# A change to a kernel

A Trainium2 kernel in raw Bass. Each change is traced through the code before it is run; then its result is given, and at the end why.

## The inputs

From the reference program:

~~~python
kernel_name = 'mk_decoder_postln_d1_seqx_r4_e58c83'
~~~

The reference program's inputs, by name, type and shape:

~~~text
x: float32 [4, 512, 512]
ctx_2048: float32 [4, 1601, 512]
mask_BxS2_bk0: bool [4, 1601]
L0_attn_Wq: float32 [512, 512]
L0_attn_Wk: float32 [512, 512]
L0_attn_Wv: float32 [512, 512]
L0_attn_Wo: float32 [512, 512]
L0_ffn_gate_w: float32 [16, 512]
L0_ffn_expert_bias: float32 [16]
L0_ffn_w_gate: float32 [16, 256, 512]
L0_ffn_w_up: float32 [16, 256, 512]
L0_ffn_w_down: float32 [16, 512, 256]
L0_ffn_sw_gate: float32 [256, 512]
L0_ffn_sw_up: float32 [256, 512]
L0_ffn_sw_down: float32 [512, 256]
~~~

## The kernel

This version passes the check below. Parts that the changes do not touch are left out, as marked.

~~~python
from contextlib import ExitStack
import numpy as np
import concourse.bass as bass
from concourse import mybir
F32 = mybir.dt.float32
F32R = mybir.dt.float32r
BF16 = mybir.dt.bfloat16
U8 = mybir.dt.uint8
U32 = mybir.dt.uint32
I32 = mybir.dt.int32
ALU = mybir.AluOpType
ACT = mybir.ActivationFunctionType
AX = mybir.AxisListType.X
P = 128
B, T, D = 4, 512, 512
NH, HD = 16, 32
M = 1601
E, I, TOPK = 16, 256, 4
EPS = 1e-5
MASKED = -1e30
TT = T // P
NT = B * TT
DC = D // P
IC = I // P
HG = NH * HD // P
# ... lines 26 to 28 left out
MQ = 402
MP = 4 * MQ
MC = -(-M // P)
ML = MP - (MC - 1) * P
MR = M - (MC - 1) * P
# ... lines 34 to 37 left out
def self_attention(nc, sem, rows, xT, x, wqkvT, woT, rope, gather_x1):
    with ExitStack() as ctx:
        def sb(name, shape, dt=F32):
            return ctx.enter_context(nc.sbuf_tensor(name, shape, dt))
# ... lines 42 to 77 left out
        scored, maxed, max_hi, max_lo = sem("scored"), sem("maxed"), sem("max_hi"), sem("max_lo")
# ... lines 79 to 83 left out
        NG = B * HG
        assert HG == TT
# ... lines 86 to 88 left out
        def weight_load(n):
# ... lines 90 to 92 left out
            assert (slot, n) == (1, DC) and HG * GW + HG * D <= 3 * HG * GW
# ... lines 94 to 101 left out
        def groups(body, finish):
            def run(eng):
                for hg in range(HG):
                    body(0, hg, hg == 0, False)
                with eng.Fori(1, B - 1) as b:
                    for hg in range(HG):
                        body(b, hg, False, False)
                for hg in range(HG):
                    body(B - 1, hg, False, hg == HG - 1)
                finish()
            return run
        with nc.Block() as block:
            @block.sync
            def _(sp):
# ... lines 116 to 127 left out
                with sp.Fori(1, B) as b:
# ... lines 129 to 131 left out
            def _(pool):
# ... lines 133 to 141 left out
                nc.gpsimd.affine_select(out=mask_qk[:, :], in_=mask_qk[:, :], compare_op=ALU.is_ge, fill=MASKED,
                                        base=0, pattern=[[-1, P]], channel_multiplier=1).then_inc(const_pool, 1)
                nc.gpsimd.affine_select(out=mask_kq[:, :], in_=mask_kq[:, :], compare_op=ALU.is_ge, fill=MASKED,
                                        base=0, pattern=[[1, P]], channel_multiplier=-1).then_inc(const_pool, 1)
                def lo_x(b):
                    pool.wait_ge(x_hi, b + 1)
                    nc.gpsimd.tensor_tensor(x_sp[:, 1, :, :], x_raw[:, :, :], x_sp[:, 0, :, :].bitcast(F32),
                                            ALU.subtract).then_inc(x_lo, 1)
                def lo_q(g):
                    pool.wait_ge(q_hi, g + 1)
                    src, _, hi, lo = split_places(0)
                    nc.gpsimd.tensor_tensor(lo, src, hi.bitcast(F32), ALU.subtract).then_inc(q_lo, 1)
                def lo_out(g, hg):
                    pool.wait_ge(o_hi, g + 1)
                    nc.gpsimd.tensor_tensor(o_sp[:, 1, hg, :], o_f[:, :], o_sp[:, 0, hg, :].bitcast(F32),
                                            ALU.subtract).then_inc(o_lo, 1)
                def group(b, hg, first, last):
# ... lines 159 to 163 left out
                    if hg == HG - 2 and not (isinstance(b, int) and b == B - 1):
# ... lines 165 to 167 left out
                groups(group, lambda: lo_out(NG - 1, HG - 1))(pool)
            @block.scalar
            def _(act):
# ... lines 171 to 189 left out
                def group(b, hg, first, last):
# ... lines 191 to 215 left out
                    if hg == HG - 2 and not (isinstance(b, int) and b == B - 1):
# ... lines 217 to 225 left out
                groups(group, lambda: hi_out(NG - 1, HG - 1))(act)
            @block.vector
            def _(dve):
# ... lines 229 to 232 left out
                for n in range(W_LOADS):
                    dve.wait_ge(w_hi, n + 1)
                    _, place, hi, lo = weight_load(n)
                    nc.vector.tensor_tensor(lo, place, hi.bitcast(F32), ALU.subtract).then_inc(w_lo, 1)
                def rotate(g):
# ... lines 238 to 240 left out
                    for s in range(2):
                        part = slice(s * QK // 2, (s + 1) * QK // 2)
                        nc.vector.tensor_tensor(qk_cos[:, s, :, :], proj_ps[:, :, part], cos_t[:, :, :],
                                                ALU.mult).then_inc(roped, 1)
                        swapped = proj_ps[:, :, part].rearrange("p t (n two) -> p t n two", two=2)[:, :, :, ::-1]
                        nc.vector.tensor_tensor(qk_sin[:, s, :, :].rearrange("p t (n two) -> p t n two", two=2),
                                                swapped, sin_t[:, :, :].rearrange("p t (n two) -> p t n two", two=2),
                                                ALU.mult).then_inc(roped, 1)
# ... lines 249 to 256 left out
                    nc.vector.tensor_tensor(lo, src, hi.bitcast(F32), ALU.subtract).then_inc(k_lo, 1)
# ... lines 258 to 272 left out
                def finish_out(g):
                    dve.wait_ge(den_inv, g * 3 + 3)
                    nc.vector.tensor_tensor(o_f[:, :], o_ps[:, :], o_f[:, :], ALU.mult).then_inc(o_scaled, 1)
# ... lines 276 to 283 left out
                def group(b, hg, first, last):
# ... lines 285 to 290 left out
                    for qt in range(TT):
                        for h in range(GH):
                            n = qt * GH + h
                            dve.wait_ge(scored, g * GH * TT + n + 1)
# ... lines 295 to 305 left out
                    nc.vector.tensor_scalar(neg_max[:, :, :, 0], row_max[:, :, :], -1.0, None,
                                            ALU.mult).then_inc(max_hi, 1)
                    dve.wait_ge(max_hi, g + 1)
                    nc.vector.scalar_tensor_tensor(neg_max[:, :, :, 1], row_max[:, :, :], -1.0,
                                                   neg_max[:, :, :, 0].bitcast(F32), ALU.mult, ALU.subtract
# ... lines 311 to 319 left out
                def finish():
                    for part in range(3):
                        invert_sums(NG - 1, part)
                    finish_out(NG - 1)
                    add_residual(B - 1)
# ... lines 325 to 329 left out
            def _(pe):
# ... lines 331 to 350 left out
                def scores(g, qt, half):
                    w = (qt + 1) * P
                    for h in range(2 * half, 2 * half + 2):
                        n = qt * GH + h
                        if qt == 0:
                            pe.wait_ge(q_stacked, g * GH + h + 1)
                            pe.wait_ge(k_stacked, g * GH + h + 1)
                        if n >= 2:
                            pe.wait_ge(maxed, g * GH * TT + n - 1)
                        else:
                            pe.wait_ge(exped, g * GH * TT)
                        wide = max(w, 2 * P)
                        nc.tensor.matmul(score_ps[:, n % 2, 0:wide], q_st[0:3 * HD, h, qt * P:w],
                                         k_st[0:3 * HD, h, 0:wide], start=True, stop=False)
                        nc.tensor.matmul(score_ps[:, n % 2, w - P:w], ident_b[:, :], mask_qk[:, :],
                                         start=False, stop=True).then_inc(scored, 1)
# ... lines 367 to 392 left out
                def group(b, hg, first, last):
# ... lines 394 to 411 left out
                    for n in range(2 * TT):
                        scores(g, n // 2, n % 2)
# ... lines 414 to 447 left out
                groups(group, lambda: project_out(B - 1))(pe)
def layer_norm(nc, sem, ctx, rows, name, by_scalar=False):
# ... lines 450 to 455 left out
    rooted, inverted, normed = sem(name + "_rooted"), sem(name + "_inverted"), sem(name + "_normed")
# ... lines 457 to 459 left out
    def aggregate(dve, b):
        if b == 0:
            nc.vector.memset(eps[:, :], EPS).then_inc(eps_set, 1)
        for t in range(b * TT, b * TT + TT):
            dve.wait_ge(gathered, t + 1)
            nc.vector.bn_aggr(mean_var[:, t, :], stats[:, t, :]).then_inc(aggregated, 1)
    def root(act, b):
        mine = slice(b * TT, b * TT + TT)
        act.wait_ge(eps_set, 1)
        act.wait_ge(aggregated, b * TT + TT)
        nc.scalar.activation(rstd[:, mine], mean_var[:, mine, 1], ACT.Sqrt, bias=eps[:, 0:1]).then_inc(rooted, 1)
    def normalise(dve, b):
        mine = slice(b * TT, b * TT + TT)
        dve.wait_ge(aggregated, b * TT + TT)
        nc.vector.tensor_scalar(half_v[:, mine], mean_var[:, mine, 1], EPS, -0.5, ALU.add, ALU.mult
                                ).then_inc(inverted, 1)
        dve.wait_ge(rooted, b + 1)
        nc.vector.reciprocal(rstd[:, mine], rstd[:, mine]).then_inc(inverted, 1)
        for n in range(2):
            dve.wait_ge(inverted, b * 5 + 2 + n)
            nc.vector.tensor_tensor(half_v[:, mine], half_v[:, mine], rstd[:, mine], ALU.mult).then_inc(inverted, 1)
        dve.wait_ge(inverted, b * 5 + 4)
        nc.vector.scalar_tensor_tensor(rstd[:, mine], half_v[:, mine], 1.5, rstd[:, mine], ALU.add, ALU.mult
                                       ).then_inc(inverted, 1)
        dve.wait_ge(inverted, b * 5 + 5)
        if by_scalar:
            nc.vector.scalar_tensor_tensor(half_v[:, mine], mean_var[:, mine, 0], -1.0, rstd[:, mine],
                                           ALU.mult, ALU.mult).then_inc(shifted, 1)
            return
        for t in range(b * TT, b * TT + TT):
            nc.vector.tensor_scalar(rows[:, t, :], rows[:, t, :], mean_var[:, t, 0:1], rstd[:, t:t + 1],
                                    ALU.subtract, ALU.mult).then_inc(normed, 1)
    def root_and_scale(act, b):
        root(act, b)
        act.wait_ge(shifted, b + 1)
        for t in range(b * TT, b * TT + TT):
            nc.scalar.activation(rows[:, t, :], rows[:, t, :], ACT.Identity, bias=half_v[:, t:t + 1],
                                 scale=rstd[:, t:t + 1]).then_inc(normed, 1)
    return gather, aggregate, root_and_scale if by_scalar else root, normalise, normed
def cross_attention(nc, sem, rows, x1_norm, ctxT, ctx_rows, mask, gather_x2):
    with ExitStack() as ctx:
        def sb(name, shape, dt=F32):
            return ctx.enter_context(nc.sbuf_tensor(name, shape, dt))
        _, aggregate, root, normalise, normed = x1_norm
        RING = 3
        raw = sb("raw", [P, RING, M])
        ct = sb("ct", [P, 2, DC, MP], F32R)
        cr = sb("cr", [P, 2, MC, D], F32R)
        x1_t = sb("x1_t", [P, 2, DC, T], F32R)
        mask_u8 = sb("mask_u8", [1, MP], U8)
        mask_bias = sb("mask_bias", [1, 2, MP], BF16)
        any_kept = sb("any_kept", [1, 1])
        weigh = sb("weigh", [P, MP])
# ... lines 513 to 521 left out
        raw_in = [sem(f"c_raw_in{slot}") for slot in range(RING)]
        mask_in = sem("c_mask_in")
        consts, zeroed = sem("c_consts"), sem("c_zeroed")
        raw_hi = sem("c_raw_hi")
        raw_lo_v, raw_lo_p = sem("c_raw_lo_v"), sem("c_raw_lo_p")
        bias_set, any_found, kept_done = sem("c_bias_set"), sem("c_any_found"), sem("c_kept_done")
        scored, maxed, exped, inverted = sem("c_scored"), sem("c_maxed"), sem("c_exped"), sem("c_inverted")
        turned, hi_done, lo_done = sem("c_turned"), sem("c_hi_done"), sem("c_lo_done")
        read_out, written = sem("c_read_out"), sem("c_written")
        SCALE = float(D) ** -0.5
        GR = M // D
        row_groups = [(c, min(c + GR, MC - 1)) for c in range(0, MC - 1, GR)] + [(MC - 1, MC)]
        LOADS = DC + len(row_groups)
# ... lines 535 to 541 stand in the diff
            if t + TT < NT:
                turns.append(("x", t + TT))
        place_in_turns = {what: k for k, what in enumerate(turns)}
        def places(n):
            if n < DC:
                return raw[:, n % RING, 0:M], ct[:, 0, n, 0:M], ct[:, 1, n, 0:M]
            c0, c1 = row_groups[n - DC]
            k = P if c1 < MC else MR
            return (raw[0:k, n % RING, 0:(c1 - c0) * D],
                    *(cr[0:k, part, c0:c1, :].rearrange("p c d -> p (c d)") for part in range(2)))
# ... lines 552 to 562 stand in the diff
                cols = slice(what[1] % TT * P, (what[1] % TT + 1) * P)
                return bank.rearrange("p (c q) -> p c q", c=DC), *(x1_t[:, part, :, cols] for part in range(2))
            c0, c1 = TG[what[2]]
            k = P if c1 < MC else ML
            return (bank[0:k, 0:(c1 - c0) * P],
                    *(weigh_t[0:k, part, c0:c1, :].rearrange("p c q -> p (c q)") for part in range(2)))
        with nc.Block() as block:
            @block.sync
            def _(sp):
                def load(b, n):
                    dst = places(n)[0]
                    if n < DC:
                        sp.dma_start(dst, ctxT[b, :, n, :]).then_inc(raw_in[n % RING], 16)
                    elif n < LOADS - 1:
                        c0, c1 = row_groups[n - DC]
                        sp.dma_start(dst.rearrange("p (c d) -> p c d", d=D),
                                     ctx_rows[b, c0 * P:c1 * P, :].rearrange("(c p) d -> p c d", p=P)
# ... lines 580 to 607 stand in the diff
                        nc.gpsimd.tensor_tensor(lo, src, hi.bitcast(F32), ALU.subtract).then_inc(raw_lo_p, 1)
            @block.scalar
            def _(act):
                def hi_context(b, n):
                    act.wait_ge(raw_in[n % RING], loaded(b, n))
                    if n < DC:
                        act.wait_ge(scored, b * TT)
                    else:
                        act.wait_ge(read_out, b * TT)
                    src, hi, _ = places(n)
                    nc.scalar.activation(hi, src, ACT.Copy).then_inc(raw_hi, 1)
                def hi_turned(what):
                    act.wait_ge(turned, place_in_turns[what] + 1)
                    if what[0] == "w":
                        act.wait_ge(read_out, what[1])
                    elif what[1] >= TT:
                        act.wait_ge(scored, what[1] - TT + 1)
                    src, hi, _ = turned_place(what)
                    nc.scalar.activation(hi, src, ACT.Copy).then_inc(hi_done, 1)
                def exponentials(n):
                    qt = n % TT
                    act.wait_ge(maxed, n * 2 + 2)
                    if n >= 1:
                        act.wait_ge(turned, place_in_turns["w", n - 1, NG - 1] + 1)
# ... lines 632 to 634 left out
                def tile(n):
                    b, qt = n // TT, n % TT
                    if qt == 0:
                        hi_context(b, DC)
                        hi_context(b, DC + 1)
                    hi_turned(("w", n, 0))
                    hi_turned(("w", n, 1))
                    if qt == 0:
                        hi_context(b, DC + 2)
                    hi_turned(("w", n, 2))
                    if qt == 0:
                        hi_context(b, DC + 3)
                    hi_turned(("w", n, 3))
                    if qt == 0:
                        hi_context(b, DC + 4)
                    if n + TT < NT:
                        hi_turned(("x", n + TT))
                    if qt == TT - 2 and b + 1 < B:
                        hi_context(b + 1, 0)
                    if n + 1 < NT:
                        exponentials(n + 1)
# ... lines 656 to 669 stand in the diff
            @block.vector
            def _(dve):
                def lo_context(b, n):
                    src, hi, lo = places(n)
                    dve.wait_ge(raw_hi, b * LOADS + n + 1)
                    nc.vector.tensor_tensor(lo, src, hi.bitcast(F32), ALU.subtract).then_inc(raw_lo_v, 1)
                def lo_turned(what):
                    dve.wait_ge(hi_done, place_in_turns[what] + 1)
                    src, hi, lo = turned_place(what)
# ... lines 679 to 693 stand in the diff
                    if qt == 0:
                        nc.vector.tensor_copy(kept[:, :], score_ps[:, 0, MQ:MQ + 1]).then_inc(kept_done, 1)
                    nc.vector.tensor_reduce(stat[:, qt % 2, 0:1], score_ps[:, :, 0:MQ],
                                            mybir.AxisListType.XY, ALU.max).then_inc(maxed, 1)
                    dve.wait_ge(maxed, n * 2 + 1)
                    nc.vector.tensor_scalar(stat[:, qt % 2, 1:2], stat[:, qt % 2, 0:1], 0.1 * MASKED, -SCALE,
                                            ALU.max, ALU.mult).then_inc(maxed, 1)
                def invert(n):
# ... lines 702 to 709 left out
                    nc.vector.tensor_tensor(stat[:, qt % 2, 3:4], stat[:, qt % 2, 3:4], kept[:, :],
                                            ALU.mult).then_inc(inverted, 1)
                def write(n):
# ... lines 713 to 715 left out
                    nc.vector.scalar_tensor_tensor(row, out_ps[:, n % 2, :], stat[:, n % 2, 3:4], row,
                                                   ALU.mult, ALU.add).then_inc(written, 1)
                    dve.wait_ge(written, n + 1)
                    gather_x2(n)
                def tile(n):
# ... lines 721 to 724 left out
                    if qt == 0:
                        lo_context(b, DC)
                        lo_context(b, DC + 1)
                    lo_turned(("w", n, 0))
                    lo_turned(("w", n, 1))
                    if qt == 0:
                        lo_context(b, DC + 2)
                    lo_turned(("w", n, 2))
                    if qt == 0:
                        lo_context(b, DC + 3)
                    lo_turned(("w", n, 3))
                    if n + 1 < NT:
                        maximum(n + 1)
                    if qt == 0:
                        lo_context(b, DC + 4)
                    if n + TT < NT:
# ... lines 741 to 768 stand in the diff
                write(NT - 1)
            @block.tensor
            def _(pe):
                def turn(what):
                    k = place_in_turns[what]
                    if k >= 2:
# ... lines 775 to 781 stand in the diff
                    else:
                        c0, c1 = TG[what[2]]
                        pe.wait_ge(exped, what[1] + 1)
                        for c in range(c0, c1):
                            rest = P if c < MC - 1 else ML
                            mm = nc.tensor.transpose(turn_ps[0:rest, k % 2, (c - c0) * P:(c - c0 + 1) * P],
                                                     weigh[:, c * P:c * P + rest], ident[:, :])
                    mm.then_inc(turned, 1)
                def scores(n, behind):
                    b, qt = n // TT, n % TT
                    pe.wait_ge(exped, n)
                    pe.wait_ge(lo_done, place_in_turns["x", n] + 1)
                    if qt == 0:
                        pe.wait_ge(any_found, b + 1)
                        pe.wait_ge(bias_set, b + 1)
                        nc.tensor.matmul(score_ps[:, 0, MQ:MQ + 1], ones_f[:, :], any_kept[:, :], start=True,
                                         stop=True)
                    if qt == 1:
                        pe.wait_ge(kept_done, b + 1)
                    for f in range(4):
                        nc.tensor.matmul(score_ps[:, f, 0:MQ], ones_b[:, :], mask_bias[:, b % 2, f * MQ:(f + 1) * MQ],
                                         start=True, stop=False)
                    for c in range(DC):
                        if qt == 0:
                            pe.wait_ge(*split(b, c))
                        for xs, cs in PASSES:
                            for f in range(4):
                                mm = nc.tensor.matmul(score_ps[:, f, 0:MQ], x1_t[:, xs, c, qt * P:(qt + 1) * P],
                                                      ct[:, cs, c, f * MQ:(f + 1) * MQ], start=False,
                                                      stop=(c == DC - 1 and (xs, cs) == PASSES[-1]))
                        if c == DC - 1:
                            mm.then_inc(scored, 1)
                        for what in behind[c]:
                            turn(what)
                def read(n, first, last):
# ... lines 817 to 819 left out
                    for c in range(first, last):
                        k = P if c < MC - 1 else ML
                        pe.wait_ge(lo_done, place_in_turns["w", n, c // 4] + 1)
                        if qt == 0:
                            pe.wait_ge(*split(b, min(DC + c // GR, LOADS - 1)))
                        for m, (ws, cs) in enumerate(PASSES):
                            mm = nc.tensor.matmul(out_ps[:, n % 2, :], weigh_t[0:k, ws, c, :], cr[0:k, cs, c, :],
                                                  start=(c == 0 and m == 0), stop=(c == MC - 1 and m == 2))
# ... lines 828 to 836 stand in the diff
                    read(n, 0, MC)
                turn(("w", NT - 1, 0))
                turn(("w", NT - 1, 1))
                for i, (c0, c1) in enumerate(TG):
                    read(NT - 1, c0, c1)
                    if i + 2 < NG:
                        turn(("w", NT - 1, i + 2))
def route(nc, sem, rows, x2_norm, gate_wT, expert_bias, x2_rows, plan, load_shared, hi_shared):
    slot_of, weight_of, token_at, expert_at = plan
    _, x2_aggregate, x2_root, x2_normalise, x2_normed = x2_norm
    with ExitStack() as ctx:
        def sb(name, shape, dt=F32):
            return ctx.enter_context(nc.sbuf_tensor(name, shape, dt))
        MARKS = 4
        N_TILES = T * B // SLOTS
# ... lines 852 to 867 left out
        assert 2 ** 4 == E
# ... lines 869 to 891 left out
        gate_in, consts = sem("r_gate_in"), sem("r_consts")
# ... lines 893 to 895 left out
        scored, step, ranks = sem("r_scored"), sem("r_step"), sem("r_ranks")
# ... lines 897 to 900 left out
        with nc.Block() as block:
            @block.sync
            def _(sp):
                sp.wait_ge(consts, CONSTS)
# ... lines 905 to 907 left out
                for b in range(B):
# ... lines 909 to 911 left out
                sp.wait_ge(x2_out, B * 16)
            @block.gpsimd
            def _(pool):
                nc.gpsimd.memset(ident[:, :], 1.0).then_inc(consts, 1)
                nc.gpsimd.memset(earlier[:, :], 1.0).then_inc(consts, 1)
                nc.gpsimd.memset(ones_b[:, :], 1.0).then_inc(consts, 1)
                nc.gpsimd.memset(gw[:, :, :], 0.0).then_inc(consts, 1)
                for table, pattern, up in ((count, [[1, P]], 0), (steps_of, [[SLOTS, N_TILES]], 0),
                                           (token_id, [[P, NT]], 1)):
                    nc.gpsimd.iota(table[:, :], pattern=pattern, base=0, channel_multiplier=up,
                                   allow_small_or_imprecise_dtypes=True).then_inc(consts, 1)
                pool.wait_ge(consts, 7)
                nc.gpsimd.affine_select(out=ident[:, :], in_=ident[:, :], compare_op=ALU.is_equal, fill=0.0,
                                        base=0, pattern=[[-1, P]], channel_multiplier=1).then_inc(consts, 1)
                nc.gpsimd.affine_select(out=earlier[:, :], in_=earlier[:, :], compare_op=ALU.is_ge, fill=0.0,
                                        base=-1, pattern=[[1, P]], channel_multiplier=-1).then_inc(consts, 1)
            @block.scalar
            def _(act):
                for b in range(B):
# ... lines 931 to 940 left out
                for b in range(B):
                    if b + 1 < B:
# ... lines 943 to 948 left out
                    nc.scalar.activation(score[:, b * TT:(b + 1) * TT, :],
                                         score_ps[:, :].rearrange("p (t e) -> p t e", e=P)[:, :, 0:E],
                                         ACT.Sigmoid).then_inc(scored, 1)
# ... lines 952 to 961 left out
            def _(dve):
# ... lines 963 to 966 left out
                def choose():
                    dve.wait_ge(scored, B)
# ... lines 969 to 980 left out
                    dve.wait_ge(consts, CONSTS)
# ... lines 982 to 990 left out
                    assert n_step[0] == N_COUNTED
                def weigh():
                    for j in range(TOPK):
                        stepped(nc.vector.tensor_tensor(picked[:, j, :, :], hit[:, j, :, :], score[:, :, :], ALU.mult))
# ... lines 995 to 1002 left out
                    stepped(nc.vector.tensor_tensor(weight_of[:, :, :], weight_of[:, :, :],
                                                    total[:, :].unsqueeze(1).broadcast_to([P, TOPK, NT]), ALU.mult))
                def lay_out():
# ... lines 1006 to 1027 left out
                    stepped(nc.vector.scalar_tensor_tensor(place[:, :, :],
                                                           first[:, 0:E].unsqueeze(1).broadcast_to([P, NT, E]),
                                                           float(SLOTS), ranks_of, ALU.mult, ALU.add))
# ... lines 1031 to 1033 left out
                    for j in range(TOPK):
                        stepped(nc.vector.tensor_tensor(picked[:, j, :, :], hit[:, j, :, :], place[:, :, :], ALU.mult))
# ... lines 1036 to 1055 left out
                for b in range(B):
# ... lines 1057 to 1059 left out
                nc.vector.tensor_tensor(gw_sp[:, 1, :, :], gw[:, :, :], gw_sp[:, 0, :, :].bitcast(F32),
                                        ALU.subtract).then_inc(gw_lo, 1)
                for b in range(B):
                    if b + 1 < B:
                        x2_normalise(dve, b + 1)
                    for c in range(DC):
                        dve.wait_ge(x2_hi, b * DC + c + 1)
                        nc.vector.tensor_tensor(x2_t[:, b % 2, 1, c, :], turn_ps[:, c, :],
                                                x2_t[:, b % 2, 0, c, :].bitcast(F32), ALU.subtract).then_inc(x2_lo, 1)
# ... lines 1069 to 1074 left out
            def _(pe):
                def turn(b, c):
                    if c == 0:
                        pe.wait_ge(x2_normed, b * TT + TT)
                    if b >= 1:
                        pe.wait_ge(x2_lo, (b - 1) * DC + c + 1)
                    for t in range(TT):
                        mm = nc.tensor.transpose(turn_ps[:, c, t * P:(t + 1) * P],
                                                 rows[:, b * TT + t, c * P:(c + 1) * P], ident[:, :])
                    mm.then_inc(turned, 1)
# ... lines 1085 to 1093 left out
                def turn_scores(b):
                    pe.wait_ge(logits_out, b + 1)
                    if b >= 1:
                        pe.wait_ge(scored, b)
# ... lines 1098 to 1120 left out
                pe.wait_ge(consts, CONSTS)
                for c in range(DC):
                    turn(0, c)
                pe.wait_ge(gw_lo, 1)
                for b in range(B):
                    for c in range(DC):
                        logit(b, c)
                        if b + 1 < B:
                            turn(b + 1, c)
# ... lines 1130 to 1133 left out
def routed_experts(nc, sem, w_experts, x2_rows, y_rows, plan, lo_shared):
    _, _, token_at, expert_at = plan
    with ExitStack() as ctx:
        def sb(name, shape, dt=F32):
            return ctx.enter_context(nc.sbuf_tensor(name, shape, dt))
        HALVES = SLOTS // P
        GATE, UP, DOWN = range(3)
        PART = WE // 3
        assert PART == DC * I == IC * D
        w_raw = sb("e_w_raw", [P, 2, 3, PART])
        w_sp = sb("e_w_sp", [P, 2, 3, 2, PART], F32R)
        index = sb("e_index", [P, 2, HALVES], U32)
# ... lines 1146 to 1156 left out
        consts = sem("e_consts")
# ... lines 1158 to 1182 left out
        with nc.Block() as block:
            @block.sync
            def _(sp):
                def load(m, par, part, expert):
                    if past(m, 2):
                        sp.wait_ge(w_lo[part], m - 1)
                        sp.wait_ge(consts, 2)
                    sp.dma_start(w_raw[:, par, part, :],
                                 w_experts[bass.ds(expert, 1), :, part * PART:(part + 1) * PART]
                                 .rearrange("o p n -> p (o n)")).then_inc(w_in[part][par], 16)
# ... lines 1193 to 1195 left out
                def step(n, par):
                    if exists(n + 3):
                        expert = which(n + 3)
                        load(n + 3, 1 - par, GATE, expert)
                        load(n + 3, 1 - par, UP, expert)
                    if exists(n + 2):
                        load(n + 2, par, DOWN, which(n + 2))
                    if exists(n):
                        sp.wait_ge(y_first, n + 1)
                        sp.wait_ge(y_second, n + 1)
                        sp.wait_ge(consts, 2)
# ... lines 1207 to 1209 left out
                sp.wait_ge(consts, 2)
# ... lines 1211 to 1214 left out
            def _(pool):
                nc.gpsimd.memset(ident[:, :], 1.0).then_inc(consts, 1)
                pool.wait_ge(consts, 1)
                nc.gpsimd.affine_select(out=ident[:, :], in_=ident[:, :], compare_op=ALU.is_equal, fill=0.0,
                                        base=0, pattern=[[-1, P]], channel_multiplier=1).then_inc(consts, 1)
                def step(n, par):
                    m, par = n + 3, 1 - par
                    if exists(m):
                        ready = m + 1 if isinstance(m, int) else pool.to_reg(m + 1)
                        pool.wait_ge(consts, 2)
                        pool.wait_ge(indexed, ready)
                        for half in range(HALVES):
                            nc.gpsimd.indirect_dma_start(
                                x_g[:, par, half, :], None, x2_rows,
                                bass.IndirectOffsetOnAxis(ap=index[:, par, half:half + 1], axis=0)
# ... lines 1230 to 1273 left out
            def _(dve):
                def lo_w(m, par, part):
                    dve.wait_ge(w_hi[part], m + 1)
                    nc.vector.tensor_tensor(w_sp[:, par, part, 1, :], w_raw[:, par, part, :],
                                            w_sp[:, par, part, 0, :].bitcast(F32), ALU.subtract
                                            ).then_inc(w_lo[part], 1)
                def step(n, par):
                    if exists(n + 3):
# ... lines 1282 to 1286 left out
                        nc.vector.tensor_scalar(index[:, 1 - par, :], token_at[:, bass.ds(m * HALVES, HALVES)],
                                                1.0, None, ALU.mult).then_inc(indexed, 1)
                    if isinstance(n, int) and n == -AHEAD:
                        lo_shared(dve)
                    if exists(n + 2):
                        lo_w(n + 2, par, GATE)
                        lo_w(n + 2, par, UP)
                        for i in range(2):
                            dve.wait_ge(x_hi, (n + 2) * 2 + i + 1)
                            some = slice(i * DC // 2, (i + 1) * DC // 2)
                            nc.vector.tensor_tensor(x_t[:, par, 1, some, :], turn_ps[:, i, :, :],
                                                    x_t[:, par, 0, some, :].bitcast(F32), ALU.subtract
                                                    ).then_inc(x_lo, 1)
                    if exists(n + 1):
# ... lines 1301 to 1306 left out
                        nc.vector.tensor_tensor(h_f[:, 1 - par, :, :], up_ps[:, 1 - par, :, :], gated[:, 1 - par, :, :],
                                                ALU.mult).then_inc(h_done, 1)
                        dve.wait_ge(h_hi, m + 1)
                        nc.vector.tensor_tensor(h_sp[:, 1 - par, 1, :, :], h_f[:, 1 - par, :, :],
                                                h_sp[:, 1 - par, 0, :, :].bitcast(F32), ALU.subtract
                                                ).then_inc(h_lo, 1)
                    if exists(n):
# ... lines 1314 to 1316 left out
                        nc.vector.tensor_scalar(y[:, par, 1, :], down_ps[:, 1, :], 1.0, None, ALU.mult
# ... lines 1318 to 1320 left out
            def _(pe):
# ... lines 1322 to 1335 left out
                def turn(m, par):
                    for half in range(HALVES):
                        pe.wait_ge(x_in[half][par], times(m, par) * 8)
                    for c in range(DC):
                        i = c // (DC // 2)
                        if c % (DC // 2) == 0 and past(m, 1):
                            pe.wait_ge(x_lo, (m - 1) * 2 + i + 1)
                        for half in range(HALVES):
                            mm = nc.tensor.transpose(turn_ps[:, i, c % (DC // 2), half * P:(half + 1) * P],
                                                     x_g[:, par, half, c * P:(c + 1) * P], ident[:, :])
                        if c % (DC // 2) == DC // 2 - 1:
                            mm.then_inc(x_turned, 1)
# ... lines 1348 to 1360 left out
                def step(n, par):
                    if exists(n + 1):
                        front(n + 1, 1 - par, GATE)
                    if exists(n + 2):
                        turn(n + 2, par)
# ... lines 1366 to 1369 left out
                pe.wait_ge(consts, 2)
                steps(step, pe)
def combine(nc, sem, rows, w_sp, y_rows, plan, out):
    slot_of, weight_of, _, _ = plan
    with ExitStack() as ctx:
        def sb(name, shape, dt=F32):
            return ctx.enter_context(nc.sbuf_tensor(name, shape, dt))
        gather, aggregate, root, normalise, normed = layer_norm(nc, sem, ctx, rows, "norm3", by_scalar=True)
        RING = 4
        PART = WE // 3
        assert PART == DC * I == IC * D
        y_g = sb("y_g", [P, RING, TOPK, D])
# ... lines 1382 to 1390 left out
        consts = sem("s_consts")
# ... lines 1392 to 1395 left out
        y_in = [sem(f"y_in{slot}") for slot in range(RING)]
        added, stored = sem("y_added"), sem("f_stored")
        with nc.Block() as block:
            @block.sync
            def _(sp):
                for b in range(B):
                    sp.wait_ge(normed, (b + 1) * TT)
                    sp.dma_start(out[b].rearrange("(t p) d -> p t d", p=P), rows[:, b * TT:(b + 1) * TT, :]
                                 ).then_inc(stored, 16)
                sp.wait_ge(stored, B * 16)
            @block.gpsimd
            def _(pool):
                nc.gpsimd.memset(ident[:, :], 1.0).then_inc(consts, 1)
                pool.wait_ge(consts, 1)
                nc.gpsimd.affine_select(out=ident[:, :], in_=ident[:, :], compare_op=ALU.is_equal, fill=0.0,
                                        base=0, pattern=[[-1, P]], channel_multiplier=1).then_inc(consts, 1)
                for t in range(NT):
                    for j in range(TOPK):
                        if t >= RING:
                            u = t - RING
                            pool.wait_ge(added, (u - u % 2) * TOPK + 2 * j + u % 2 + 1)
                        nc.gpsimd.indirect_dma_start(
                            y_g[:, t % RING, j, :], None, y_rows,
                            bass.IndirectOffsetOnAxis(ap=slot_of[:, j, t:t + 1], axis=0)
                        ).then_inc(y_in[t % RING], 16)
            @block.scalar
            def _(act):
# ... lines 1423 to 1441 left out
                root(act, 0)
# ... lines 1443 to 1445 left out
                root(act, 1)
                root(act, 2)
                root(act, 3)
            @block.vector
            def _(dve):
                def lo_x2(b, c):
                    dve.wait_ge(x2_hi, b * DC + c + 1)
                    nc.vector.tensor_tensor(x2_t[:, 1, c, b * T:(b + 1) * T], turn_ps[:, c % 2, :],
                                            x2_t[:, 0, c, b * T:(b + 1) * T].bitcast(F32), ALU.subtract
                                            ).then_inc(x2_lo, 1)
                def front(b):
# ... lines 1457 to 1460 left out
                    nc.vector.tensor_tensor(h_f[:, :, :], up_ps[:, :, :], gated[:, :, :], ALU.mult).then_inc(h_done, 1)
                    dve.wait_ge(h_hi, b + 1)
                    nc.vector.tensor_tensor(h_sp[:, b % 2, 1, :, :], h_f[:, :, :],
                                            h_sp[:, b % 2, 0, :, :].bitcast(F32), ALU.subtract).then_inc(h_lo, 1)
                def add_routed(first, last, behind_shared=False):
                    for pair in range(first, last, 2):
                        for j in range(TOPK):
                            for t in (pair, pair + 1):
                                if j == 0:
                                    dve.wait_ge(y_in[t % RING], 16 * TOPK * (t // RING + 1))
# ... lines 1471 to 1474 left out
                                nc.vector.scalar_tensor_tensor(rows[:, t, :], y_g[:, t % RING, j, :],
                                                               weight_of[:, j, t:t + 1], rows[:, t, :],
                                                               ALU.mult, ALU.add).then_inc(added, 1)
# ... lines 1478 to 1486 left out
                def norm(b):
# ... lines 1488 to 1491 left out
                    aggregate(dve, b)
                    normalise(dve, b)
# ... lines 1494 to 1517 left out
            def _(pe):
                def turn(b, c):
                    n = b * DC + c
                    if n >= 2:
                        pe.wait_ge(x2_lo, n - 1)
                    for t in range(TT):
                        mm = nc.tensor.transpose(turn_ps[:, c % 2, t * P:(t + 1) * P],
                                                 rows[:, b * TT + t, c * P:(c + 1) * P], ident[:, :])
                    mm.then_inc(turned, 1)
                def front(b):
                    pe.wait_ge(x2_lo, b * DC + DC)
                    for part, ps, start_at, free, done in ((0, gate_ps, 0, silu_done, gate_done),
                                                           (1, up_ps, PART, h_done, up_done)):
                        if b == 0 and part == 1:
                            for c in range(DC):
                                turn(1, c)
# ... lines 1534 to 1559 left out
                pe.wait_ge(consts, 2)
# ... lines 1561 to 1570 left out
def experts(nc, sem, rows, x2_norm, w_experts, gate_wT, expert_bias, out):
    with ExitStack() as ctx:
# ... lines 1573 to 1585 left out
        def lo_shared(dve):
            dve.wait_ge(shared_hi, 1)
            nc.vector.tensor_tensor(shared_sp[:, 1, :], shared_raw[:, :], shared_sp[:, 0, :].bitcast(F32),
                                    ALU.subtract).then_inc(shared_lo, 1)
# ... lines 1590 to 1594 left out
def decoder_block(nc, xT, x, ctxT, ctx_rows, mask, wqkvT, woT, rope, w_experts, gate_wT, expert_bias, out):
    with ExitStack() as ctx:
        def sem(name):
            return ctx.enter_context(nc.semaphore(name))
        rows = ctx.enter_context(nc.sbuf_tensor("rows", [P, NT, D], F32))
# ... lines 1600 to 1602 left out
        cross_attention(nc, sem, rows, x1_norm, ctxT, ctx_rows, mask, x2_norm[0])
# ... lines 1604 to 1644 left out
~~~

## The check

Each version is built for the chip and then run in the instruction-level simulator with its race detector on. The run must end, and the outputs must be finite and agree with the reference within bounds. A version can fail by a data race, a semaphore race, a deadlock, NaN or inf, wrong values, a read of memory that it has not written, or a refusal by the build. The simulator fills memory that was never written with NaN and refuses most reads of bytes that still belong to an earlier tile. The race detector takes semaphore waits and drains, with what follows from them, as order. Queue order serves between TensorE's matmuls and transposes, except in the row-tile case below; on another engine it does not order a compute instruction's write after an earlier compute instruction's read, whatever the distance. It also counts as data races, when nothing orders them, two engines on one PSUM bank and 32-partition quadrant, reads included; two matmuls from different row tiles of one tiling mode into one bank and quadrant; and two Pool instructions in which different Q7 cores both read or both write the same 16 partitions, the cores being counted from each operand's start partition. A wait on an engine's compute instruction covers its earlier compute instructions. Most reads of SBUF or PSUM bytes last written under another tensor's name are refused, padding included.

## Change 1, to the kernel above

~~~diff
--- before.py
+++ after.py
@@ -535,7 +535,8 @@
         POOL_LOADS = (1, 3)
         TG = [(c, min(c + 4, MC)) for c in range(0, MC, 4)]
         NG = len(TG)
-        assert LOADS % RING == 0 and NG == 4 and LOADS == DC + 5
+        assert LOADS % RING == 0 and NG == 4 and LOADS == DC + 5 and TT == DC
+        LATE_NORMS = {1: 2, TT + 1: 3}
         turns = [("x", t) for t in range(TT)]
         for t in range(NT):
             turns += [("w", t, i) for i in range(NG)]
@@ -552,11 +553,15 @@
         def loaded(b, n):
             return b * (16 * LOADS // RING) + 16 * (n // RING + 1)
         def split(b, n):
-            n, behind = n % LOADS, n // LOADS
-            if n in POOL_LOADS:
-                return raw_lo_p, (b + behind) * len(POOL_LOADS) + POOL_LOADS.index(n) + 1
+            b, n = b + n // LOADS, n % LOADS
+            if by_pool(b, n):
+                return raw_lo_p, (b - 1) * len(POOL_LOADS) + POOL_LOADS.index(n) + 1
+            if b == 0:
+                return raw_lo_v, n + 1
             mine = [m for m in range(LOADS) if m not in POOL_LOADS]
-            return raw_lo_v, (b + behind) * len(mine) + mine.index(n) + 1
+            return raw_lo_v, LOADS + (b - 1) * len(mine) + mine.index(n) + 1
+        def by_pool(b, n):
+            return b >= 1 and n in POOL_LOADS
         def turned_place(what):
             bank = turn_ps[:, place_in_turns[what] % 2, :]
             if what[0] == "x":
@@ -580,28 +585,37 @@
                                      ).then_inc(raw_in[n % RING], 16)
                     else:
                         sp.dma_start(dst, ctx_rows[b, (MC - 1) * P:M, :]).then_inc(raw_in[n % RING], 16)
-                for b in range(B):
+                load(0, 0)
+                sp.dma_start(mask_u8[:, 0:M], mask[0]).then_inc(mask_in, 16)
+                for n in range(1, LOADS):
+                    if n >= RING:
+                        sp.wait_ge(*split(0, n - RING))
+                    load(0, n)
+                for b in range(1, B):
+                    sp.wait_ge(bias_set, b)
+                    sp.wait_ge(any_found, b)
+                    sp.dma_start(mask_u8[:, 0:M], mask[b]).then_inc(mask_in, 16)
                     for n in range(LOADS):
-                        if b >= 1 or n >= RING:
-                            sp.wait_ge(*split(b, n - RING))
+                        sp.wait_ge(*split(b, n - RING))
                         load(b, n)
-                        if n == RING - 1:
-                            if b == 0:
-                                sp.wait_ge(consts, 5)
-                            else:
-                                sp.wait_ge(bias_set, b)
-                                sp.wait_ge(any_found, b)
-                            sp.dma_start(mask_u8[:, 0:M], mask[b]).then_inc(mask_in, 16)
             @block.gpsimd
             def _(pool):
                 nc.gpsimd.memset(ident[:, :], 1.0).then_inc(consts, 1)
                 nc.gpsimd.memset(ones_b[:, :], 1.0).then_inc(consts, 1)
                 nc.gpsimd.memset(ones_f[:, :], 1.0).then_inc(consts, 1)
-                nc.gpsimd.memset(mask_u8[:, :], 0).then_inc(consts, 1)
+                nc.gpsimd.memset(mask_u8[:, M:MP], 0).then_inc(consts, 1)
                 pool.wait_ge(consts, 4)
                 nc.gpsimd.affine_select(out=ident[:, :], in_=ident[:, :], compare_op=ALU.is_equal, fill=0.0,
                                         base=0, pattern=[[-1, P]], channel_multiplier=1).then_inc(consts, 1)
-                for b in range(B):
+                def set_bias(b):
+                    pool.wait_ge(mask_in, b * 16 + 16)
+                    if b >= 2:
+                        pool.wait_ge(scored, (b - 1) * TT)
+                    nc.gpsimd.tensor_scalar(mask_bias[:, b % 2, :], mask_u8[:, :], 1.0, -MASKED, ALU.subtract,
+                                            ALU.mult).then_inc(bias_set, 1)
+                set_bias(0)
+                for b in range(1, B):
+                    set_bias(b)
                     for n in POOL_LOADS:
                         pool.wait_ge(raw_hi, b * LOADS + n + 1)
                         src, hi, lo = places(n)
@@ -656,14 +670,15 @@
                     if qt == TT - 2 and b + 1 < B:
                         for c in range(1, DC):
                             hi_context(b + 1, c)
+                root(act, 0)
                 act.wait_ge(zeroed, 4)
-                for b in range(B):
+                hi_context(0, 0)
+                for c in range(1, DC):
+                    hi_turned(("x", c - 1))
+                    hi_context(0, c)
+                hi_turned(("x", TT - 1))
+                for b in range(1, B):
                     root(act, b)
-                hi_context(0, 0)
-                for t in range(TT):
-                    hi_turned(("x", t))
-                for c in range(1, DC):
-                    hi_context(0, c)
                 exponentials(0)
                 for n in range(NT):
                     tile(n)
@@ -679,15 +694,11 @@
                     nc.vector.tensor_tensor(lo, src, hi.bitcast(F32), ALU.subtract).then_inc(lo_done, 1)
                 def find_any(b):
                     dve.wait_ge(mask_in, b * 16 + 16)
-                    if b >= 1:
+                    if b == 0:
+                        dve.wait_ge(consts, 5)
+                    else:
                         dve.wait_ge(scored, (b - 1) * TT + 1)
                     nc.vector.tensor_reduce(any_kept[:, :], mask_u8[:, :], AX, ALU.max).then_inc(any_found, 1)
-                def set_bias(b):
-                    dve.wait_ge(mask_in, b * 16 + 16)
-                    if b >= 2:
-                        dve.wait_ge(scored, (b - 1) * TT)
-                    nc.vector.tensor_scalar(mask_bias[:, b % 2, :], mask_u8[:, :], 1.0, -MASKED, ALU.subtract,
-                                            ALU.mult).then_inc(bias_set, 1)
                 def maximum(n):
                     qt = n % TT
                     dve.wait_ge(scored, n + 1)
@@ -741,28 +752,30 @@
                         lo_turned(("x", n + TT))
                     if qt == TT - 3 and b + 1 < B:
                         find_any(b + 1)
-                        set_bias(b + 1)
                     if qt == TT - 2 and b + 1 < B:
                         for c in range(DC):
-                            if c not in POOL_LOADS:
+                            if not by_pool(b + 1, c):
                                 lo_context(b + 1, c)
-                for b in range(B):
-                    aggregate(dve, b)
+                    if n in LATE_NORMS:
+                        normalise(dve, LATE_NORMS[n])
+                aggregate(dve, 0)
                 for part in range(2):
                     nc.vector.memset(ct[:, part, :, M:MP].bitcast(F32), 0.0).then_inc(zeroed, 1)
                     nc.vector.memset(cr[:, part, MC - 1, :].bitcast(F32), 0.0).then_inc(zeroed, 1)
+                find_any(0)
+                dve.wait_ge(zeroed, 4)
                 normalise(dve, 0)
-                dve.wait_ge(zeroed, 4)
                 lo_context(0, 0)
-                for t in range(TT):
-                    lo_turned(("x", t))
-                find_any(0)
-                set_bias(0)
-                for c in range(1, DC):
-                    if c not in POOL_LOADS:
-                        lo_context(0, c)
+                lo_turned(("x", 0))
+                lo_context(0, 1)
+                lo_turned(("x", 1))
+                lo_context(0, 2)
+                lo_turned(("x", 2))
+                lo_context(0, 3)
+                lo_turned(("x", 3))
                 for b in range(1, B):
-                    normalise(dve, b)
+                    aggregate(dve, b)
+                normalise(dve, 1)
                 maximum(0)
                 for n in range(NT):
                     tile(n)
@@ -775,7 +788,7 @@
                         pe.wait_ge(lo_done, k - 1)
                     if what[0] == "x":
                         t = what[1]
-                        pe.wait_ge(normed, (t // TT + 1) * TT)
+                        pe.wait_ge(normed, t + 1)
                         for c in range(DC):
                             mm = nc.tensor.transpose(turn_ps[:, k % 2, c * P:(c + 1) * P],
                                                      rows[:, t, c * P:(c + 1) * P], ident[:, :])
@@ -828,9 +841,9 @@
                     if last == MC:
                         mm.then_inc(read_out, 1)
                 pe.wait_ge(consts, 5)
-                for t in range(TT):
-                    turn(("x", t))
-                scores(0, ((), (), (), ()))
+                turn(("x", 0))
+                turn(("x", 1))
+                scores(0, ((("x", 2),), (("x", 3),), (), ()))
                 for n in range(NT - 1):
                     scores(n + 1, ((("w", n, 0), ("w", n, 1)), (("w", n, 2),), (("w", n, 3),),
                                    (("x", n + TT),) if n + TT < NT else ()))
~~~

### Trace

1. The hunks in order.
 - Constants: the assert gains `TT == DC`, and `LATE_NORMS = {1: 2, 5: 3}` appears.
 - `split`: batch 0 is counted wholly on `raw_lo_v`, and `by_pool` is new.
 - SP: the batch 0 mask DMA follows `load(0, 0)` with no wait. Later masks go before each batch's loads.
 - Pool: the `mask_u8` memset shrinks to `M:MP`, `set_bias` moves here, and Pool skips batch 0 splits.
 - ACT: `root(0)` comes first, context and x turns alternate, and roots 1 to 3 follow.
 - DVE: `find_any(0)` waits `consts` 5, `set_bias` is gone, and the prologue is reordered. Norms 2 and 3 sit at the end of tiles 1 and 5.
 - PE: the x turn waits `normed >= t + 1`, and x2 and x3 are turned inside `scores(0)`.

2. Constants. T = 512 and D = 512 give TT = DC = 4. M = 1601 gives MC = 13, GR = 3, five row groups and LOADS = 9. Then 9 % 3 = 0 and NG = 4, so the assert holds.

3. `split` counts. Batch 0 on DVE runs `lo_context(0, 0..3)` in the prologue and 4 to 8 in tile 0, so `raw_lo_v` reaches n+1 for load n, as `return raw_lo_v, n + 1` says. In batch 1 DVE does 0, 2, 4, 5, 6, 7, 8, giving 10, 11, 12, 13, 14, 15, 16. `split(1, 5)` gives 9 + 0 + 3 + 1 = 13, which agrees. `split(2, -3)` normalises to (1, 6), giving 14. `split(1, -3)` gives (0, 6), so 7. Pool's first split is (1, 1), and `(b - 1) * 2 + 0 + 1` is 1. `split(3, 3)` gives 6, the last Pool increment. DVE's loop in tile 2 uses `not by_pool(b + 1, c)` with b+1 >= 1, so it still skips 1 and 3.

4. Does every byte of `mask_u8` have a writer before its first read? The DMA writes 0:1601 and the memset writes 1601:1608, disjoint bytes. Pool reads in `set_bias(0)` after `pool.wait_ge(consts, 4)`, reached only when all four memsets are done (the select comes after that wait), and after `mask_in` 16. DVE reads after `mask_in` 16 and `consts` 5. Both halves are ordered. A one-byte dtype may start at an odd address, as the Trainium skill's SBUF page states.

5. Is the mask overwritten early? `sp.wait_ge(bias_set, b)` and `sp.wait_ge(any_found, b)` precede mask b, so both readers of b-1 have finished. Those readers had also passed their `mask_in` waits, so no later DMA can fill the count of 16 they need.

6. `set_bias` on Pool takes uint8 SBUF input and bf16 SBUF output with immediate scalars, and touches no PSUM. All operands start at partition 0, so the same Q7 core serves them. For `mask_bias[:, b % 2]`, b = 2 waits `scored >= 4`, so scores 0 to 3 have read slot 0. Those scores had waited `bias_set >= 1`, which orders the earlier Pool write too. Batch 3 waits 8, past the readers of slot 1. Batch 1 writes a fresh slot. PE reads only after `bias_set >= b + 1`.

7. `any_kept`: `find_any(b)` waits `scored >= (b-1)*4 + 1`, after the matmul that reads the previous value. This closes.

8. Could the new SP order deadlock? Mask 1 follows `load(0, 8)`, which needs `split(0, 5)` = 6, given by DVE tile 0. `find_any(1)` is in tile 1, which is later. Mask 2 follows `load(1, 8)`, which needs `split(1, 5)` = 13 from tile 4, plus `bias_set` 2 and `any_found` 2. `find_any(2)` is in tile 5. Mask 3 similarly needs tile 8, and its reader is tile 9. Pool's `set_bias(2)` waits for mask 2 after Pool has done (1, 1) and (1, 3), so it holds back nothing that `load(1, n)` needs. `load(1, 4)` waits `raw_lo_p` 1, and Pool reaches that after `set_bias(1)`, whose mask was issued before `load(1, 0)`. No cycle forms.

9. The prologue by hand.
 - DVE does aggregate 0, the memsets, `find_any(0)`, normalise 0, ctx0, x0, ctx1, x1, ctx2, x2, ctx3, x3.
 - ACT does root 0, ctx0, x0, ctx1, x1, ctx2, x2, ctx3, x3, the same order. Thus `raw_hi` rises 1 to 4 for ctx 0 to 3 and `hi_done` rises 1 to 4 for x 0 to 3.
 - PE does x0 and x1, then `scores(0)`. It waits `lo_done` 1, `any_found` 1 and `bias_set` 1, and c = 0 waits `raw_lo_v` 1. Then x2 waits `lo_done >= 1`. At c = 1 `raw_lo_v` 2 is needed, then x3 waits `lo_done >= 2`.
 - At c = 3 `raw_lo_v` 4 needs DVE past x2, which needs PE's x2 turn, already issued at c = 0. At c = 2 the value 3 needs DVE past x1 only.
 - `load(0, 3)` needs `raw_lo_v` 1. ACT's root 0 needs `aggregated` 4 and `eps_set`, both earlier on DVE. Nothing waits in a circle.

10. Do the turn indices match PE's order? It is x0, x1, x2, x3, w(0,0) and so on, the order of `turns`. The bank of x2 is 0, and its earlier content was read by ACT, then by DVE, before `lo_done` 1. During `scores(0)` PE reads columns 0:128 of `x1_t` while ACT and DVE write columns of tiles 1 to 3, which are disjoint. x4 reuses columns 0:128 after `scored >= 1`.

11. Zeroed padding. ACT and DVE both still pass `zeroed` 4 before any context work. PE reaches `ct[..., M:MP]` only after `raw_lo_v` 1, signalled by DVE after its wait. This closes.

12. Batch 0 `ct` low halves for n = 1, 3 now come from DVE, and Pool rewrites them in batch 1. Pool waits `raw_hi >= 11`. ACT signalled that after `scored >= 4`, and PE had waited `raw_lo_v >= 2` before reading. The write after write and the write after read are both ordered. For the raw slot, `load(0, 4)` waits `raw_lo_v` 2, after DVE's read of slot 1. This closes.

13. Norms. `normed` rises once per t in order, since normalise is called for 0, 1, 2, 3, so `normed >= t + 1` means row t is done. x4 to x7 are turned during PE iterations 0 to 3, and normalise 1 is in the prologue. x8 is turned at n = 4, and normalise 2 ends tile 1. x12 is turned at n = 8, and normalise 3 ends tile 5. `inverted` values b*5+k match, and `rooted` reaches 4 from ACT's prologue after `aggregate(1..3)` on DVE. ACT's roots 1 to 3 wait on aggregates that DVE issues right after x3, whose high part ACT has already issued. `maximum(0)` and `exponentials(0)` follow on both.

14. Does the weaker `normed` wait break `write(n)`, which reads row n on DVE after DVE wrote it? The start of `write` is left out. Row n's output on `read_out` follows scores of n, which follow PE's turn of row n, which waited `normed >= n + 1`. So any wait on that output still covers row n. Row n is all that `write(n)` touches.

15. Weighing. Every moved producer keeps a wait before its reader, the counts agree, and no cycle appears. The riskiest access is Pool's `set_bias(0)` read of `mask_u8` with the DMA no longer behind `consts`. It is closed by the disjoint `M:MP` memset with `pool.wait_ge(consts, 4)` and `pool.wait_ge(mask_in, b * 16 + 16)`. The forecast is that the version passes.

Verdict before the run: it passes the check (chance of passing: 90 in 100).

### Result

The version failed with a data race.

~~~text
RaceCondition: Single-core race (core 0)
WRITE(mask_u8) without proper synchronization with prior op WRITE(mask_u8) which is Pool instruction #54, but this WRITE is only synchronized with Pool instructions through #50. The current op is SDMA packets on HWDGE queue of SP (qSPDynamicHW) engines 0 (#13 on engine 0).
The two writes touch different bytes of one aligned 4-byte SBUF block, which the hardware read-modify-writes as a unit.
Prior Instruction I-5756 :  PL Memset out=[dt.uint8@mask_u8_set+1601:[[1608, 1], [1, 7]]] mode=Const constant=0  update:S[c_consts]++1
Current Instruction I-5673 :  SP DMACopy out=[dt.uint8@mask_u8_set:[[1608, 1], [1, 1601]]] in=[dt.uint8@mask_set:[[1, 1], [1, 1601]]] queue=qSPDynamicHW mode=Copy oob_is_err=True cce_op=AluOpType.bypass single_packet=False ant_dge_precooked=True  update:S[c_mask_in]+=16
~~~

## Trying a fix

The message names two unordered writes of mask_u8: Pool #54, the memset of 7 bytes from 1601, and SP's DMA of bytes 0 to 1600. They are disjoint, but 1600 and 1601 share the aligned block 1600 to 1603, which is rewritten as a unit. Change 1 put the first mask DMA behind load(0, 0) without `sp.wait_ge(consts, 5)`; the order reaches only Pool #50. Both readers wait for both writers, which does not order the writers. Narrowing the memset cannot separate them, since M = 1601 is odd. The DMA must wait for the memset. Restoring the wait at the DMA's new place keeps its position; padding after `mask_in` would hold PE's `consts` 5 behind the DMA. Later mask DMAs wait for `bias_set`, signalled by Pool after the memset.

~~~diff
--- before.py
+++ after.py
@@ -587,4 +587,5 @@
                         sp.dma_start(dst, ctx_rows[b, (MC - 1) * P:M, :]).then_inc(raw_in[n % RING], 16)
                 load(0, 0)
+                sp.wait_ge(consts, 5)
                 sp.dma_start(mask_u8[:, 0:M], mask[0]).then_inc(mask_in, 16)
                 for n in range(1, LOADS):
~~~

The fifth `consts` increment comes from the select behind all four memsets, so the DMA now follows the write of byte 1601. Pool needs nothing from SP to reach 5, and its `mask_in` wait stands after the select, so no cycle forms. No count or allocation changes. The remaining risk is a second fault in the reordered prologue or the late norms, hidden by this early stop; their printed waits hold, which makes a pass likely. Chance of passing: 86 in 100.

The patched version passed the check.

The run confirms that the wait orders the two writes; the patched version was not run on a chip. It cures the fault, slightly over-ordered: `consts` 4 already covers all four memsets, and 5 adds the select. It gives up the unheld mask DMA, and `load(0, 1)` onwards queue behind the wait. "The DMA must wait for the memset" is too strong: a memset after `mask_in` also orders them. No other printed place needs mending.

## Why change 1 failed

The deciding rule comes from the message: an engine's write and a DMA's write that share an aligned 4-byte SBUF block need an order even when their bytes differ, since either can put back a stale neighbour. Before the change the memset covered all of `mask_u8`, and SP's wait for `consts` 5 kept the DMA behind it.

By the message's account a chip could lose a mask byte or a padding zero. The Trainium skill's page "DMA: Bandwidth & Descriptors" gives read-modify-write for transfers below 512 B, while this one moves 1601 B; harm on a chip from the 4-byte block rests on the message and was not run.

The trace in hindsight. Step 4 went wrong: "The DMA writes 0:1601 and the memset writes 1601:1608, disjoint bytes." It took disjoint bytes for independent writes and tested only whether both finish before the readers. It cited operand start alignment, a legality rule, which does not make two concurrent writers of one word safe. Step 15 repeated it, calling the access closed by "the disjoint `M:MP` memset with `pool.wait_ge(consts, 4)`"; that wait is on Pool and holds back no SP DMA, and `mask_in` orders only readers.

The printed code shows the signs: the diff deletes SP's `consts` wait, and 1601 = 4 * 400 + 1, so the boundary splits a word. The message supplies the 4-byte rule; someone who knew it could have found the fault by reading.

Step 6 holds: "All operands start at partition 0, so the same Q7 core serves them" is true here because `mask_u8` and `mask_bias` are also one-partition tensors, which the step leaves unsaid. The `split` counts of step 3 hold too.

To carry over. When a change drops the order between a DMA's write and an engine's write, such as a memset, because their byte ranges no longer overlap, check whether the boundary falls inside an aligned 4-byte SBUF block; if it does, the two writes still need an order.
